# Cross attention plus gathered adapter attention, output projection and residual

A Trainium2 kernel in Tile, and a series of changes to it. Each change is traced through the code, then its result is given.

The kernel projects `x` to queries, attends to the text tokens per head, projects with `Wout`, and adds the residual `x` plus rows gathered from a second attention result `o2`. Python generators are woven together: the main line (`maxima`, `less_maxima`, `contraction`) runs beside the `Fill` queues `own`, `text` and later `again`, each advanced by estimated TensorE time. `slots` hands out `NSB + 1` = 5 large tiles for transposed `x` and for queries, `xrow` holds four row tiles of tag "x", and `ps_m` holds three PSUM tiles. TensorE instructions and the sync-queue DMAs sent through `dma` are pinned to program order, and the scheduler orders all other work by tile dependencies. Output tiles that finish before their batch's `o2` exists are parked in DRAM as `early` tiles and finished later by `completed`.

## The inputs

The reference program's inputs, by name, type and shape:

~~~text
x: float32 [2, 2048, 640]
ctx_768: float32 [2, 128, 384]
L0_xattn_Wq: float32 [640, 640]
L0_xattn_Wk: float32 [384, 640]
L0_xattn_Wv: float32 [384, 640]
L0_xattn_Wq_ca: float32 [4, 640]
L0_xattn_Wk_ca: float32 [384, 640]
L0_xattn_Wv_ca: float32 [384, 640]
L0_xattn_Wout: float32 [640, 640]
L0_xattn_b_out: float32 [640]
~~~

## The kernel

This version passes the check below.

~~~python
from contextlib import ExitStack
import concourse.bass as bass
import concourse.tile as tile
from concourse import mybir
from concourse.masks import make_identity
from concourse._compat import with_exitstack
F32 = mybir.dt.float32
AF = mybir.ActivationFunctionType
ALU = mybir.AluOpType
AX = mybir.AxisListType
P = 128
HEADS = 8
T = 4
WITHIN = "within"
class TensorInOrder:
    def __init__(self, tc):
        self.tc, self.us = tc, 0.0
    def matmul(self, out, lhsT, rhs, **kw):
        ins = self.tc.nc.tensor.matmul(out, lhsT, rhs, **kw)
        self.tc.keep_in_program_order(ins)
        n = 1
        for size in rhs.shape[1:]:
            n *= size
        if min(lhsT.shape[0], lhsT.shape[1]) <= 32:
            self.us += (n / 1.2 + 97) / 2e3
        elif min(lhsT.shape[0], lhsT.shape[1]) <= 64:
            self.us += (n / 1.2 + 54) / 1e3
        else:
            self.us += 2 * max(n / 1.2, 109) / 1e3
    def transpose(self, out, in_, ident):
        ins = self.tc.nc.tensor.transpose(out, in_, ident)
        self.tc.keep_in_program_order(ins)
        self.us += 0.109
class Fill:
    def __init__(self, done, *parts):
        self.done, self.parts, self.open, self.us = done, list(parts), False, 0.0
    def add(self, *parts):
        self.parts += parts
    def blocked(self):
        return not self.parts or any(
            not w() if callable(w) else w not in self.done
            for w in getattr(self.parts[0], "needs", ())
        )
    def step(self, pe):
        if self.blocked():
            return False
        before = pe.us
        at = next(self.parts[0], self)
        self.us += pe.us - before
        self.open = at is WITHIN
        if at is self:
            self.parts.pop(0)
        return True
class Stage:
    def __init__(self, done, what, gen, *needs):
        self.done, self.what, self.gen, self.needs = done, what, gen, needs
    def __iter__(self):
        return self
    def __next__(self):
        self.needs = ()
        try:
            return next(self.gen)
        except StopIteration:
            self.done.add(self.what)
            raise
class Slots:
    def __init__(self, done, pool, number):
        self.done, self.pool = done, pool
        self.users = [set() for _ in range(number)]
    def free(self, n):
        return lambda: sum(u <= self.done for u in self.users) >= n
    def tile(self, shape, name, users):
        at = next(i for i, u in enumerate(self.users) if u <= self.done)
        self.users[at] = set(users)
        return self.pool.tile(shape, F32, tag=f"slot{at}", name=name)
class Mix:
    def __init__(self, pe, *fills):
        self.pe, self.fills, self.at = pe, [[f, w, f.us] for f, w in fills], None
    def step(self):
        if self.at is not None and self.at.open:
            return self.at.step(self.pe)
        for f, w, us in sorted(self.fills, key=lambda x: (x[0].us - x[2]) / x[1]):
            if f.step(self.pe):
                self.at = f
                return True
        return False
    def run(self, us=None):
        while us is None or us > 0:
            before = self.pe.us
            if not self.step():
                return 0.0
            if us is not None:
                us -= self.pe.us - before
        return us
    def until(self, done, what):
        while what not in done:
            for f, _, _ in self.fills:
                if any(getattr(p, "what", None) == what for p in f.parts):
                    while self.at is not None and self.at is not f and self.at.open:
                        self.at.step(self.pe)
                    self.at = f
                    if not f.step(self.pe):
                        assert what in done or self.step(), what
                    break
            else:
                assert what in done, what
@with_exitstack
def kernel_body(
    ctx: ExitStack,
    tc: tile.TileContext,
    x: bass.AP,
    enc: bass.AP,
    Wq: bass.AP,
    Wk: bass.AP,
    Wv: bass.AP,
    Wq_ca: bass.AP,
    Wk_ca: bass.AP,
    Wv_ca: bass.AP,
    Wout: bass.AP,
    b_out: bass.AP,
    out: bass.AP,
):
    nc = tc.nc
    pe = TensorInOrder(tc)
    B, S, H = x.shape
    NTOK, CAD = enc.shape[1], enc.shape[2]
    NK = NTOK - T
    D = H // HEADS
    NCH = H // P
    NCC = CAD // P
    NST = S // P
    NSB = S // 512
    HALF = H // 2
    SCALE = float(D) ** -0.5
    NUM, DEN = CAD - 1, S - 1
    T1 = T - 1
    Y = HEADS * T1
    D2 = 2 * D
    R = D2 - P
    G = 32
    ONE = Y + T
    const = ctx.enter_context(tc.tile_pool(name="const", bufs=1))
    xrow = ctx.enter_context(tc.tile_pool(name="xrow", bufs=4))
    xqp = ctx.enter_context(tc.tile_pool(name="xqp", bufs=1))
    hbm = ctx.enter_context(tc.tile_pool(name="hbm", bufs=2, space=bass.MemoryType.DRAM))
    done = set()
    slots = Slots(done, xqp, NSB + 1)
    ps_m = ctx.enter_context(tc.tile_pool(name="ps_m", bufs=3, space=bass.MemoryType.PSUM))
    ps_a = ctx.enter_context(tc.tile_pool(name="ps_a", bufs=1, space=bass.MemoryType.PSUM))
    def dma(out, in_):
        tc.keep_in_program_order(nc.sync.dma_start(out, in_))
    matmul = pe.matmul
    transpose = pe.transpose
    ps_turns = [ps_m]
    ps_turn = [0]
    def mm_tile(name, pool=None):
        if pool is None:
            pool = ps_turns[ps_turn[0] % len(ps_turns)]
            ps_turn[0] += 1
        return pool.tile([P, 512], F32, tag="mm", name=name)
    on = ["A"]
    turn = [0]
    def evacuate(dst, src):
        turn[0] += 1
        if on[0][turn[0] % len(on[0])] == "A":
            nc.scalar.copy(dst, src)
        else:
            nc.vector.tensor_copy(dst, src)
    ident = const.tile([P, P], F32, name="ident")
    make_identity(nc, ident)
    def band(t, pattern, width, base=0):
        nc.gpsimd.memset(t, 1.0)
        nc.gpsimd.affine_select(
            out=t, in_=t, compare_op=ALU.is_ge, fill=0.0,
            base=base, pattern=pattern, channel_multiplier=1,
        )
        nc.gpsimd.affine_select(
            out=t, in_=t, compare_op=ALU.is_ge, fill=0.0,
            base=width - 1 - base, pattern=[[-a, n] for a, n in pattern], channel_multiplier=-1,
        )
    side = const.tile([P, 2], F32, name="side")
    band(side, [[-D, 2]], D)
    quarter = const.tile([P, 4], F32, name="quarter")
    band(quarter, [[-R, 4]], R)
    halves = const.tile([P, 2], F32, name="halves")
    nc.gpsimd.tensor_tensor(halves, quarter[:, :2], quarter[:, 2:], ALU.add)
    ones4 = const.tile([P, 4], F32, name="ones4")
    band(ones4, [[-G, 4]], 1, -ONE)
    ones = const.tile([P, 1], F32, name="ones")
    nc.vector.tensor_reduce(ones, ones4, AX.X, ALU.add)
    VH = 2 * R
    VR = D - VH
    side2 = const.tile([P, 2], F32, name="side2")
    band(side2, [[-VH, 2]], VH)
    eighth = const.tile([P, HEADS], F32, name="eighth")
    band(eighth, [[-VR, HEADS]], VR)
    s2f = const.tile([P, NCC, HEADS, T], F32, name="s2f")
    nc.gpsimd.memset(s2f, 0.0)
    wq_sb = const.tile([P, NCH, H], F32, name="wq_sb")
    wq4 = const.tile([P, NCH, P], F32, name="wq4")
    wout_sb = const.tile([P, NCH, H], F32, name="wout_sb")
    wyz = const.tile([P, B, 4, 2, G], F32, name="wyz")
    wyz4 = const.tile([P, B, 4, G], F32, name="wyz4")
    nc.gpsimd.memset(wyz, 0.0)
    nc.gpsimd.memset(wyz4, 0.0)
    kpad = const.tile([P, B, 3 * 4, NK], F32, name="kpad")
    vpad = [const.tile([P, HEADS, VH + 2 * VR], F32, name=f"vpad_{b}") for b in range(B)]
    y_sb = const.tile([P, NST, HEADS, G], F32, name="y_sb")
    N2 = B * HEADS * T
    w2_sb = const.tile([N2 + 1, H], F32, name="w2_sb")
    p2pad = const.tile([P, NCC, N2 + 1], F32, name="p2pad")
    cap = ctx.enter_context(tc.tile_pool(name="cap", bufs=1))
    small = ctx.enter_context(tc.tile_pool(name="small", bufs=3))
    sp_stack = ExitStack()
    sp = sp_stack.enter_context(tc.tile_pool(name="setup", bufs=1))
    ctx_sb = sp.tile([NTOK, B, CAD], F32, name="ctx_sb")
    dma(ctx_sb, enc.rearrange("b t c -> t b c"))
    wqca_sb = sp.tile([T, H], F32, name="wqca_sb")
    dma(wqca_sb, Wq_ca)
    def by_chunk(t):
        g = t.rearrange("p (c d) -> p c d", c=4)
        return g[:, :, :P], g[:, :, P:]
    def load_x(b, st, name):
        t = xrow.tile([P, H], F32, tag="x", name=f"{name}_{b}_{st}")
        dma(t, x[b, st * P : (st + 1) * P, :])
        return t
    def block_rows(name):
        return xrow.tile([P, 4 * H], F32, tag="xz", name=name, bufs=1)
    ca0 = const.tile([P, 2, CAD], F32, name="ca0")
    def load_ca(b):
        nc.gpsimd.memset(ca0, 0.0)
        for g in range(4):
            for u in range(2):
                row = G * g + Y
                nc.gpsimd.dma_start(ca0[row : row + T, u, :], enc[b, NK:, :])
    load_ca(0)
    def load_grouped(dst, w):
        dma(dst[:, :4, :], w.rearrange("(c r) n -> r c n", c=4)[:P])
        for g in range(4):
            dma(dst[R * g : R * (g + 1), 4, :], w[D2 * g + P : D2 * (g + 1), :])
    w_c = {}
    def load_w(name, w):
        w_c[name] = sp.tile([P, NCC, H], F32, tag="w", name=f"w_{name}", bufs=3)
        dma(w_c[name], w.rearrange("(c p) n -> p c n", p=P))
    rows_of = block_rows("xz").rearrange("p (k n) -> p k n", k=4)
    for st in range(4):
        most, rest = by_chunk(x[0, st * P : (st + 1) * P, :])
        t = rows_of[:, st]
        dma(t[:, : 4 * P].rearrange("p (c d) -> p c d", c=4), most)
        dma(t[:, 4 * P :].rearrange("p (g d) -> p g d", g=4), rest)
        if st == 2:
            load_grouped(wq_sb, Wq)
    load_w("kca", Wk_ca)
    load_w("k", Wk)
    def columns(t, last):
        nc.vector.tensor_copy(
            last.rearrange("p n (g d) -> p n g d", g=4),
            t.rearrange("p n (g d) -> p n g d", g=4)[:, :, :, P:],
        )
        return lambda i, c: t[:, i, D2 * c : D2 * c + P] if c < 4 else last[:, i, :]
    ctxT = sp.tile([P, NCC, B, NTOK], F32, name="ctxT")
    caT = sp.tile([P, NCC, B * T], F32, name="caT")
    wqcaT = sp.tile([P, NCH, T], F32, name="wqcaT")
    def setup_first():
        for cc in range(NCC):
            pt = mm_tile(f"pt_ctx_{cc}")
            for b in range(B):
                transpose(
                    pt[:, b * NTOK : (b + 1) * NTOK], ctx_sb[:, b, cc * P : (cc + 1) * P], ident
                )
            evacuate(ctxT[:, cc, :, :].rearrange("p b t -> p (b t)"), pt[:, : B * NTOK])
        nc.vector.tensor_copy(
            caT.rearrange("p c (b t) -> p c b t", b=B), ctxT[:, :, :, NK:]
        )
        pw = mm_tile("pt_wqca")
        rest = sp.tile([T, P], F32, name="wqca_rest")
        nc.vector.tensor_copy(rest.rearrange("p (g d) -> p g d", g=4), by_chunk(wqca_sb)[1])
        for c in range(NCH):
            src = wqca_sb[:, D2 * c : D2 * c + P] if c < 4 else rest
            transpose(pw[:, c * T : (c + 1) * T], src, ident[:T, :T])
        nc.vector.tensor_copy(wqcaT.rearrange("p c t -> p (c t)"), pw[:, : NCH * T])
        spread_yz(wqcaT.rearrange("p (c x) t -> p c x t", x=1).to_broadcast([P, NCH, B, T]), Y)
    def spread_yz(w, k0):
        k1 = k0 + w.shape[3]
        for b in range(B):
            for j in range(2):
                nc.vector.tensor_scalar(
                    wyz[:, b, :, j, k0:k1], w[:, :4, b, :], side[:, j : j + 1], None, ALU.mult
                )
                nc.vector.tensor_scalar(
                    wyz4[:, b, 2 * j + 1, k0:k1], w[:, 4, b, :], halves[:, j : j + 1], None,
                    ALU.mult,
                )
    wq_of = columns(wq_sb, wq4)
    def setup_a2():
        mask = sp.tile([P, NCH, HEADS], F32, tag="mask", name="mask")
        nc.gpsimd.memset(mask, 0.0)
        for c in range(4):
            nc.gpsimd.tensor_copy(mask[:, c, 2 * c : 2 * c + 2], side)
        nc.gpsimd.tensor_copy(mask[:, 4, :].rearrange("p (g j) -> p g j", j=2)[:, :, 1], quarter)
        kca_of = columns(w_c["kca"], sp.tile([P, NCC, P], F32, tag="w4", name="kca4"))
        p2 = mm_tile("p2_kca")
        for c in range(NCH):
            for cc in range(NCC):
                matmul(
                    p2[:, c * B * T : (c + 1) * B * T],
                    kca_of(cc, c),
                    caT[:, cc, :],
                    start=(cc == 0),
                    stop=(cc == NCC - 1),
                )
        yield 4.0
        load_w("vca", Wv_ca)
        flat = sp.tile([P, NCH, B, T], F32, name="flat_kca")
        nc.vector.tensor_copy(flat.rearrange("p c b t -> p (c b t)"), p2[:, : NCH * B * T])
        diff = sp.tile([P, NCH, B, T1], F32, name="diff_kca")
        nc.vector.tensor_tensor(
            diff, flat[:, :, :, 1:], flat[:, :, :, :1].to_broadcast([P, NCH, B, T1]), ALU.subtract
        )
        blk = sp.tile([P, NCH, B, HEADS, T1], F32, tag="blk", name="blk_kca")
        for b in range(B):
            nc.vector.tensor_tensor(
                blk[:, :, b, :, :],
                diff[:, :, b, :].unsqueeze(2).to_broadcast([P, NCH, HEADS, T1]),
                mask.unsqueeze(3).to_broadcast([P, NCH, HEADS, T1]),
                ALU.mult,
            )
        pa = mm_tile("pa2", ps_a)
        for i in range(NCH):
            wqT = sp.tile([P, NCH, P], F32, tag="wqT", name=f"wqT_{i}", bufs=2)
            for c0, c1 in ((0, 4), (4, NCH)):
                pt = mm_tile(f"pt_wq_{i}_{c0}")
                for c in range(c0, c1):
                    transpose(
                        pt[:, (c - c0) * P : (c - c0 + 1) * P],
                        wq_of(i, c),
                        ident,
                    )
                evacuate(
                    wqT[:, c0:c1, :].rearrange("p c s -> p (c s)"), pt[:, : (c1 - c0) * P]
                )
            yield 1.5
            for c in range(NCH):
                matmul(
                    pa[:, i * B * Y : (i + 1) * B * Y],
                    wqT[:, c, :],
                    blk[:, c, :, :, :].rearrange("p b h t -> p (b h t)"),
                    start=(c == 0),
                    stop=(c == NCH - 1),
                )
            yield 1.5
        spread_yz(pa[:, : NCH * B * Y].rearrange("p (i b k) -> p i b k", i=NCH, b=B), 0)
    query = const.tile([P, NST], mybir.dt.uint32, name="query")
    def setup_rows():
        STEPS = P * NUM // DEN + 1
        steps = sp.tile([P, NST, STEPS], F32, name="steps")
        nc.gpsimd.memset(steps, 1.0)
        first = sp.tile([P, NST], F32, name="first")
        for st in range(NST):
            q0 = st * P * NUM // DEN
            nc.gpsimd.memset(first[:, st : st + 1], float(q0))
            nc.gpsimd.affine_select(
                out=steps[:, st], in_=steps[:, st], compare_op=ALU.is_ge, fill=0.0,
                base=NUM * P * st - DEN * (q0 + 1), pattern=[[-DEN, STEPS]], channel_multiplier=NUM,
            )
        counted = sp.tile([P, NST], F32, name="counted")
        nc.vector.tensor_reduce(counted, steps, AX.X, ALU.add)
        nc.vector.tensor_tensor(counted, counted, first, ALU.add)
        nc.vector.tensor_copy(query, counted)
    def setup_keys():
        load_w("v", Wv)
        k_of = columns(w_c["k"], sp.tile([P, NCC, P], F32, tag="w4", name="k4"))
        for c in range(NCH):
            pk = mm_tile(f"pk_{c}")
            for cc in range(NCC):
                matmul(
                    pk[:, : B * NTOK],
                    k_of(cc, c),
                    ctxT[:, cc, :, :].rearrange("p b t -> p (b t)"),
                    start=(cc == 0),
                    stop=(cc == NCC - 1),
                )
            pk3 = pk[:, : B * NTOK].rearrange("p (b t) -> p b t", b=B)[:, :, :NK]
            for i in range(2 if c < 4 else 4):
                of = side[:, i : i + 1] if c < 4 else quarter[:, i : i + 1]
                nc.vector.tensor_scalar(kpad[:, :, 2 * c + i, :], pk3, of, None, ALU.mult)
            yield
        setup_rows()
    def setup_values():
        by_head = Wout.rearrange("(c j d) n -> j d c n", c=4, j=2)
        for j in range(2):
            dma(wout_sb[VH * j : VH * (j + 1), :4, :], by_head[j, :VH])
        for h in range(HEADS):
            dma(
                wout_sb[VR * h : VR * (h + 1), 4, :], Wout[D * h + VH : D * (h + 1), :]
            )
        dma(w2_sb[N2:, :], b_out[None, :])
        vca = sp.tile([B * T, NCH * P], F32, name="vca")
        def spread(dst, src, u):
            s4 = src.rearrange("p (h d) -> p h d", h=4)
            d4 = dst[:, 4 * u : 4 * u + 4, :]
            evacuate(d4[:, :, :VH], s4[:, :, :VH])
            for j in range(2):
                evacuate(
                    d4.rearrange("p (g j) d -> p g j d", j=2)[
                        :, :, j, VH + VR * j : VH + VR * (j + 1)
                    ],
                    s4.rearrange("p (g j) d -> p g j d", j=2)[:, :, j, VH:],
                )
        for u in range(2):
            pv = mm_tile(f"pvca_{u}")
            for cc in range(NCC):
                matmul(
                    pv[: B * T, :HALF],
                    caT[:, cc, :],
                    w_c["vca"][:, cc, u * HALF : (u + 1) * HALF],
                    start=(cc == 0),
                    stop=(cc == NCC - 1),
                )
            s4 = pv[: B * T, :HALF].rearrange("p (h d) -> p h d", h=4)
            evacuate(
                vca[:, : 4 * P].rearrange("p (h d) -> p h d", d=VH)[:, 4 * u : 4 * u + 4],
                s4[:, :, :VH],
            )
            evacuate(
                vca[:, 4 * P :].rearrange("p (h d) -> p h d", d=VR)[:, 4 * u : 4 * u + 4],
                s4[:, :, VH:],
            )
            yield
        pt = mm_tile("pt_vca")
        for c in range(NCH):
            transpose(
                pt[:, c * B * T : (c + 1) * B * T], vca[:, c * P : (c + 1) * P],
                ident[: B * T, : B * T],
            )
        vcaT = sp.tile([P, NCH, B, T], F32, name="vcaT")
        evacuate(vcaT.rearrange("p c b t -> p (c b t)"), pt[:, : NCH * B * T])
        mask = sp.tile([P, NCH, HEADS], F32, tag="mask", name="mask_v")
        nc.gpsimd.memset(mask, 0.0)
        for c in range(4):
            nc.gpsimd.tensor_copy(mask[:, c, 2 * c : 2 * c + 2], side2)
        nc.gpsimd.tensor_copy(mask[:, 4, :], eighth)
        blk = sp.tile([P, NCH, B, HEADS, T], F32, tag="blk", name="blk_vca")
        for b in range(B):
            nc.vector.tensor_tensor(
                blk[:, :, b, :, :],
                vcaT[:, :, b, :].unsqueeze(2).to_broadcast([P, NCH, HEADS, T]),
                mask.unsqueeze(3).to_broadcast([P, NCH, HEADS, T]),
                ALU.mult,
            )
        yield
        for b in range(B):
            nc.gpsimd.memset(vpad[b], 0.0)
            for u in range(2):
                pv = mm_tile(f"pv_{b}_{u}")
                for cc in range(NCC):
                    matmul(
                        pv[:, :HALF],
                        ctxT[:, cc, b, :],
                        w_c["v"][:, cc, u * HALF : (u + 1) * HALF],
                        start=(cc == 0),
                        stop=(cc == NCC - 1),
                    )
                spread(vpad[b][:NK], pv[:NK, :HALF], u)
                yield
        for u in range(2):
            pw = mm_tile(f"pw2_{u}")
            for c in range(NCH):
                matmul(
                    pw[:N2, :HALF],
                    blk[:, c, :, :, :].rearrange("p b h t -> p (b h t)"),
                    wout_sb[:, c, u * HALF : (u + 1) * HALF],
                    start=(c == 0), stop=(c == NCH - 1),
                )
            evacuate(w2_sb[:N2, u * HALF : (u + 1) * HALF], pw[:N2, :HALF])
            yield
    late = ExitStack()
    pools = {}
    def open_late():
        for name, bufs in (("ea", 2), ("prod", 1), ("e", 2), ("ht", 5), ("eb", 1), ("pT", 1)):
            pools[name] = late.enter_context(tc.tile_pool(name=f"p_{name}", bufs=bufs))
    xt = {}
    blocks = [(b, sb) for b in range(B) for sb in range(NSB)]
    yz_of, o2_of, q_of, e_of, pT_of, xr_of, early_of = {}, {}, {}, {}, {}, {}, {}
    whole = set()
    def x_tile(b, sb, again):
        users = [] if again else [("yz", b, sb)]
        users += [("q", b, sb)] if again or b == 0 else []
        t = slots.tile([P, 4, NCH, P], f"xt_{b}_{sb}", users)
        for kind in ("q",) if again else ("q", "yz") if b == 0 else ("yz",):
            xt[kind, b, sb] = t
        return t
    def x_first():
        t = x_tile(0, 0, False)
        flat = t.rearrange("p k c s -> p (k c s)")
        for n in range(4 * NCH):
            k, c = divmod(n, NCH)
            if n % 4 == 0:
                pt = mm_tile(f"pt_x_{n // 4}")
            transpose(
                pt[:, n % 4 * P : (n % 4 + 1) * P], rows_of[:, k, c * P : (c + 1) * P], ident
            )
            if n % 4 == 3:
                evacuate(flat[:, (n - 3) * P : (n + 1) * P], pt)
    def x_block(b, sb, again=False):
        t = x_tile(b, sb, again)
        xi = block_rows(f"xi_{b}_{sb}")
        most = xi[:, : 4 * 4 * P].rearrange("p (c r a) -> p c r a", c=4, a=R)
        rest = xi[:, 4 * 4 * P :].rearrange("p (r a) -> p r a", a=R)
        v = x[b, 512 * sb : 512 * (sb + 1), :].rearrange("(r s) (c d) -> s c r d", s=R, c=4)
        for i in range(4):
            rows = slice(R * i, R * (i + 1))
            dma(most[rows], v[:, :, :, R * i : R * (i + 1)])
            dma(rest[rows], v[:, i, :, P:])
        for k in range(4):
            nc.vector.transpose(
                t[:, k, :4], most[:, :, 4 * k : 4 * (k + 1)].rearrange("p c r a -> p c (r a)")
            )
        nc.vector.transpose(t[:, :, 4], rest.rearrange("p (k r) a -> p k (r a)", k=4))
        yield
    def yz_block(b, sb):
        t = xt["yz", b, sb]
        yz = yz_of[b, sb] = cap.tile([P, 2, 512], F32, tag="yz", name=f"yz_{b}_{sb}", bufs=NSB + 1)
        ps = [mm_tile(f"pyz_{b}_{sb}_{u}") for u in range(2)]
        for c in range(4):
            half = slice(2 * G * (c % 2), 2 * G * (c % 2 + 1))
            matmul(
                ps[c // 2][half, :], wyz[:, b, c, :, :].rearrange("p j k -> p (j k)"), t[:, :, c, :],
                start=True, stop=False, skip_group_check=True,
            )
        for u in range(2):
            half = slice(2 * R * u, 2 * R * (u + 1))
            matmul(
                ps[u], wyz4[half, b, :, :].rearrange("p g k -> p (g k)"), t[half, :, 4, :],
                start=False, stop=True, skip_group_check=True,
            )
        for u in range(2):
            nc.scalar.activation(yz[:, u, :], ps[u], AF.Identity, bias=ones)
        yield
        for u in range(2):
            py = mm_tile(f"pt_y_{b}_{sb}_{u}")
            for k in range(4):
                transpose(py[:, k * P : (k + 1) * P], yz[:, u, k * P : (k + 1) * P], ident)
            evacuate(
                y_sb[:, 4 * sb : 4 * sb + 4, 4 * u : 4 * u + 4, :].rearrange("p s g k -> p s (g k)"),
                py.rearrange("p (s k) -> p s k", s=4),
            )
            yield
    def maxima(b, sq, mx, sb, gap):
        yz = yz_of[b, sb]
        for ct in range(NCC):
            for u in range(2):
                q4 = sq.tile([P, 4, 512], F32, tag="sq", name=f"s1_{b}_{sb}_{ct}_{u}")
                for g in range(4):
                    matmul(
                        q4[:, g, :],
                        ca0[G * g : G * (g + 1), u, ct * P : (ct + 1) * P],
                        yz[G * g : G * (g + 1), u, :],
                        start=True,
                        stop=True,
                    )
                nc.vector.tensor_reduce(mx[:, ct, u, :, sb], q4, AX.X, ALU.max)
                yield gap
                if (ct, u) == (1, 0):
                    done.add(("half", b, sb))
    def less_maxima(b, mx):
        mt = pools["ea"].tile([P, NCC, 2, P], F32, tag="ea", name=f"mt_{b}")
        nc.gpsimd.memset(mt, 0.0)
        mt_cols = mt.rearrange("p a j (g k) -> p (a j) g k", k=32)[:, :, :, ONE]
        nc.vector.tensor_reduce(mt_cols, mx.rearrange("p a j g s -> p (a j) g s"), AX.X, ALU.max)
        yield 1.0
        for j in range(2):
            pm = mm_tile(f"pm_{b}_{j}")
            for ct in range(NCC):
                transpose(pm[:, ct * P : (ct + 1) * P], mt[:, ct, j, :], ident)
            nc.vector.tensor_tensor(ca0[:, j, :], ca0[:, j, :], pm[:, :CAD], ALU.subtract)
        yield 1.0
    def contraction(b, sq, gap):
        prod = pools["prod"].tile([P, NCC, 2, 4, Y], F32, tag="prod", name=f"prod_{b}")
        nc.gpsimd.memset(p2pad, 0.0)
        nc.gpsimd.memset(p2pad[:, :, N2:], 1.0)
        for j in range(2):
            acc = mm_tile(f"acc_{b}_{j}", ps_a)
            def contract(st, e):
                for g in range(4):
                    matmul(
                        acc[32 * g : 32 * (g + 1), :CAD],
                        y_sb[:, st, 4 * j + g, :],
                        e[:, g, :],
                        start=(st == 0),
                        stop=(st == NST - 1),
                    )
            last = None
            for st in range(NST):
                q4 = sq.tile([P, 4, 512], F32, tag="sq", name=f"s2_{b}_{j}_{st}")
                for g in range(4):
                    matmul(
                        q4[:, g, :CAD],
                        yz_of[b, st // 4][G * g : G * (g + 1), j, st % 4 * P : (st % 4 + 1) * P],
                        ca0[G * g : G * (g + 1), j, :],
                        start=True,
                        stop=True,
                    )
                e = pools["ea"].tile([P, 4, CAD], F32, tag="ea", name=f"ea_{b}_{j}_{st}")
                nc.scalar.activation(e, q4[:, :, :CAD], AF.Exp, scale=SCALE)
                if last is not None:
                    contract(st - 1, last)
                last = e
                yield gap
            contract(NST - 1, last)
            accs = pools["ea"].tile([P, 4, CAD], F32, tag="ea", name=f"accs_{b}_{j}")[:, 0, :]
            nc.scalar.copy(accs, acc[:, :CAD])
            yield 1.2
            pt = mm_tile(f"pt_acc_{b}_{j}")
            for ct in range(NCC):
                transpose(pt[:, ct * P : (ct + 1) * P], accs[:, ct * P : (ct + 1) * P], ident)
            p4 = pt[:, :CAD].rearrange("p (a g k) -> p a g k", a=NCC, g=4)
            r = small.tile([P, NCC, 4], F32, tag="r1", name=f"r1_{b}_{j}")
            nc.vector.reciprocal(r, p4[:, :, :, ONE])
            nc.vector.tensor_tensor(
                prod[:, :, j, :, :], p4[:, :, :, :Y],
                r.unsqueeze(3).to_broadcast([P, NCC, 4, Y]), ALU.mult,
            )
            yield 0.0
        if b + 1 < B:
            load_ca(b + 1)
        for ct in range(NCC):
            nc.vector.tensor_reduce(
                s2f[:, ct, :, 1:],
                prod[:, ct, :, :, :].rearrange("p j g (h t) -> p h t (j g)", t=T1),
                AX.X, ALU.add,
            )
        N = NCC * HEADS
        s2 = s2f.rearrange("p a h t -> p (a h) t")
        m2 = small.tile([P, N], F32, tag="m2", name=f"m2_{b}", bufs=1)
        nc.vector.tensor_reduce(m2, s2, AX.X, ALU.max)
        p2 = small.tile([P, N, T], F32, tag="p2", name=f"p2_{b}", bufs=1)
        nc.vector.tensor_tensor(p2, s2, m2.unsqueeze(2).to_broadcast([P, N, T]), ALU.subtract)
        nc.scalar.activation(p2, p2, AF.Exp, scale=SCALE)
        r2 = small.tile([P, N], F32, tag="r2", name=f"r2_{b}", bufs=1)
        nc.vector.tensor_reduce(r2, p2, AX.X, ALU.add)
        nc.vector.reciprocal(r2, r2)
        n2 = b * HEADS * T
        nc.vector.tensor_tensor(
            p2pad[:, :, n2 : n2 + HEADS * T].rearrange("p a (h t) -> p a h t", t=T), p2.rearrange("p (a h) t -> p a h t", a=NCC),
            r2.rearrange("p (a h) -> p a h", a=NCC).unsqueeze(3).to_broadcast([P, NCC, HEADS, T]),
            ALU.mult,
        )
        yield 8.0
        pt = mm_tile(f"pt_p2_{b}")
        for ct in range(NCC):
            transpose(
                pt[: N2 + 1, ct * P : (ct + 1) * P], p2pad[:, ct], ident,
            )
        p2T = pools["ea"].tile([P, 4, CAD], F32, tag="ea", name=f"p2T_{b}")[: N2 + 1, 0, :]
        nc.scalar.copy(p2T, pt[: N2 + 1, :CAD])
        yield 1.5
        o2_of[b] = hbm.tile([CAD, H], F32, tag=f"o2_{b}", name=f"o2_{b}", bufs=1)
        for ct in range(NCC):
            o2 = pools["ea"].tile([P, 4, CAD], F32, tag="ea", name=f"o2_{b}_{ct}")
            o2 = o2.rearrange("p g k -> p (g k)")[:, :H]
            for u in range(2):
                cols = slice(u * HALF, (u + 1) * HALF)
                po = mm_tile(f"po2_{b}_{ct}_{u}")
                matmul(
                    po[:, :HALF], p2T[:, ct * P : (ct + 1) * P], w2_sb[:, cols],
                    start=True, stop=True,
                )
                evacuate(o2[:, cols], po[:, :HALF])
            dma(o2_of[b][ct * P : (ct + 1) * P, :], o2)
            yield 1.5
        done.add(("o2", b))
    def room(n):
        q_of[n] = slots.tile([P, NCH, 512], f"q_{n}", [("s", 2 * n), ("s", 2 * n + 1)])
        yield from ()
    def queries(n, chunks):
        t = xt["q", *blocks[n]]
        if n not in q_of:
            yield from room(n)
        for c in chunks:
            pq = mm_tile(f"pq_{n}_{c}")
            for i in range(NCH):
                matmul(
                    pq, wq_of(i, c), t[:, :, i, :],
                    start=(i == 0), stop=(i == NCH - 1),
                )
                if i < NCH - 1:
                    yield WITHIN
            evacuate(q_of[n][:, c, :], pq)
            yield
    def tiles(m):
        b, m = divmod(m, NST // 2)
        return [(b, 2 * m + k) for k in range(2)]
    def scores(m):
        q = q_of[m // 2]
        for b, st in tiles(m):
            rows = slice(st % 4 * P, (st % 4 + 1) * P)
            e = pools["e"].tile([P, HEADS, NTOK], F32, tag="e", name=f"p_{b}_{st}")
            for u in range(2):
                sc = mm_tile(f"sc_{b}_{st}_{u}")
                for i, c in enumerate((2 * u, 2 * u + 1, 4)):
                    to = sc[:, : 4 * NK].rearrange("p (i j k) -> p i j k", i=2, j=2)
                    n0 = 2 * c if c < 4 else 2 * (4 + u)
                    matmul(
                        to[:, i, :, :] if c < 4 else to[:, :, 1, :],
                        q[:, c, rows],
                        kpad[:, b, n0 : n0 + 2, :],
                        start=(i == 0),
                        stop=(i == 2),
                        skip_group_check=True,
                    )
                s4 = sc[:, : 4 * NK].rearrange("p (h k) -> p h k", k=NK)
                m = small.tile([P, 4], F32, tag="m", name=f"m_{b}_{st}_{u}")
                nc.vector.tensor_reduce(m, s4, AX.X, ALU.max)
                nc.vector.tensor_tensor(
                    e[:, 4 * u : 4 * u + 4, :NK], s4,
                    m.unsqueeze(2).to_broadcast([P, 4, NK]), ALU.subtract,
                )
                if u == 0:
                    yield
            et = e[:, :, :NK]
            nc.scalar.activation(et, et, AF.Exp, scale=SCALE)
            nc.gpsimd.memset(e[:, :, NK:], 0.0)
            r = small.tile([P, HEADS], F32, tag="r", name=f"r_{b}_{st}")
            nc.vector.tensor_reduce(r, et, AX.X, ALU.add)
            nc.vector.reciprocal(r, r)
            nc.gpsimd.tensor_tensor(et, et, r.unsqueeze(2).to_broadcast([P, HEADS, NK]), ALU.mult)
            e_of[b, st] = e
            yield
    def turned(m):
        eb = pools["eb"].tile([P, 4, 2, HEADS, R], F32, tag="eb", name=f"eb_{m}")
        for k, at in enumerate(tiles(m)):
            nc.vector.transpose(eb[:, :, k], e_of.pop(at).rearrange("p h (j b) -> p j h b", j=4))
        kept = hbm.tile([P, 4, 2 * HEADS * R], F32, tag="hbm", name=f"kept_{m}")
        dma(kept, eb.rearrange("p j k h a -> p j (k h a)"))
        for _ in range(3):
            yield
        pT = pT_of[m] = pools["pT"].tile([P, 4, 2, HEADS, R], F32, tag="pT", name=f"pT_{m}")
        by_keys = kept.rearrange("(i b) j n -> j b i n", i=4)
        for j in range(4):
            dma(pT[R * j : R * (j + 1)].rearrange("p i k h a -> p i (k h a)"), by_keys[j])
        yield
    def residual(m):
        xr_of[m] = [load_x(b, st, "xo") for b, st in tiles(m)]
        yield
        yield
        if ("o2", tiles(m)[0][0]) in done:
            for t, at in zip(xr_of[m], tiles(m)):
                add_second(t, *at)
            whole.add(m)
        yield
    def values(m):
        N = 2 * P
        b = tiles(m)[0][0]
        xr = xr_of.pop(m)
        pT = pT_of.pop(m)
        hsT = []
        for c0, n in ((0, 2), (2, 2), (4, 1)):
            ph = mm_tile(f"ph_{m}_{c0}")
            for k in range(n):
                for h in (2 * (c0 + k), 2 * (c0 + k) + 1) if c0 < 4 else ():
                    half = slice(VH * (h % 2), VH * (h % 2 + 1))
                    matmul(
                        ph[half, k * N : (k + 1) * N], vpad[b][:, h, :VH], pT[:, :, :, h, :].rearrange("p i k a -> p k i a"),
                        start=True, stop=True, skip_group_check=True,
                    )
            for h in (0, 2, 4, 6, 1, 3, 5, 7) if c0 == 4 else ():
                quarter = slice(R * (h // 2), R * (h // 2 + 1))
                matmul(
                    ph[quarter, :N], vpad[b][:, h, VH:], pT[:, :, :, h, :].rearrange("p i k a -> p k i a"),
                    start=(h % 2 == 0), stop=(h % 2 == 1), skip_group_check=True,
                )
            t = pools["ht"].tile([P, n * N], F32, tag=f"ht{n}", name=f"hsT_{m}_{c0}", bufs=2)
            evacuate(t, ph[:, : n * N])
            hsT += [t[:, k * N : (k + 1) * N] for k in range(n)]
            yield
        for k, (b, st) in enumerate(tiles(m)):
            rows = slice(k * P, (k + 1) * P)
            for u in range(2):
                cols = slice(u * HALF, (u + 1) * HALF)
                po = mm_tile(f"po_{b}_{st}_{u}")
                for c in range(NCH):
                    matmul(
                        po[:, :HALF], hsT[c][:, rows], wout_sb[:, c, cols],
                        start=(c == 0), stop=(c == NCH - 1),
                    )
                    if c == 2:
                        yield WITHIN
                nc.vector.tensor_tensor(xr[k][:, cols], xr[k][:, cols], po[:, :HALF], ALU.add)
                yield
            if ("o2", b) in done:
                if m not in whole:
                    add_second(xr[k], b, st)
                dma(out[b, st * P : (st + 1) * P, :], xr[k])
            else:
                early_of[b, st] = hbm.tile([P, H], F32, tag="early", name=f"early_{b}_{st}", bufs=8)
                dma(early_of[b, st], xr[k])
    def add_second(t, b, st):
        nc.gpsimd.indirect_dma_start(
            out=t, out_offset=None, in_=o2_of[b],
            in_offset=bass.IndirectOffsetOnAxis(ap=query[:, st : st + 1], axis=0),
            compute_op=ALU.add,
        )
    def completed(b, st):
        t = pools["ea"].tile([P, 4, CAD], F32, tag="ea", name=f"xe_{b}_{st}")
        t = t.rearrange("p g k -> p (g k)")[:, :H]
        dma(t, early_of.pop((b, st)))
        add_second(t, b, st)
        dma(out[b, st * P : (st + 1) * P, :], t)
        yield
    def stage(what, gen, *needs):
        return Stage(done, what, gen, *needs)
    def together(*live):
        live = list(live)
        while live:
            for g in list(live):
                at = WITHIN
                while at is WITHIN:
                    at = next(g, live)
                    if at is live:
                        live.remove(g)
                    else:
                        yield at
    def chain(*parts):
        for p in parts:
            yield from p
    def weave(main, fill):
        due = 0.0
        for gap in main:
            due = fill.run(due + gap)
    mx_of = {}
    sq_stack = ExitStack()
    sq = sq_stack.enter_context(tc.tile_pool(name="ps_sq", bufs=1, space=bass.MemoryType.PSUM))
    units = B * NST // 2
    def begin(b):
        mx_of[b] = small.tile([P, NCC, 2, 4, NSB], F32, tag="mx", name=f"mx_{b}", bufs=1)
    def ahead(m):
        parts, needs, more = [], [], []
        if m + 1 < units:
            more = [turned(m + 1), residual(m + 1)]
        if m + 2 < units:
            parts.append(stage(("s", m + 2), scores(m + 2)))
        n = m // 2 + 2
        if NSB <= n < len(blocks):
            if m % 2 == 0:
                parts.insert(0, room(n))
                parts.append(queries(n, (0, 1, 2)))
                needs += [("again", *blocks[n]), slots.free(1)]
            else:
                parts.append(stage(("q", *blocks[n]), queries(n, (3, 4))))
        return stage(("t", m), together(*more, chain(*parts), values(m)), *needs)
    setup_first()
    begin(0)
    x_first()
    def adapter_stages(kind, b, sb, *needs):
        gen = x_block(b, sb) if kind == "x" else yz_block(b, sb)
        return stage((kind, b, sb), gen, *needs)
    def early(n):
        needs = [("x", *blocks[n])] if n else []
        return stage(("q", *blocks[n]), queries(n, range(NCH)), slots.free(1), *needs)
    own = Fill(
        done,
        adapter_stages("x", 0, 1),
        stage("keys", setup_keys()),
        adapter_stages("yz", 0, 1, ("half", 0, 0)),
        adapter_stages("x", 0, 2),
        stage("values", setup_values()),
        adapter_stages("yz", 0, 2, ("half", 0, 1)),
        adapter_stages("x", 0, 3),
        adapter_stages("yz", 0, 3, ("half", 0, 2)),
    )
    text = Fill(done, *[early(n) for n in range(NSB)])
    Mix(pe, (text, 1)).run(5.0)
    fill = Mix(pe, (own, 1), (text, 1))
    weave(setup_a2(), fill)
    own.parts.insert(0, adapter_stages("yz", 0, 0))
    for sb in range(NSB):
        fill.until(done, ("yz", 0, sb))
        weave(maxima(0, sq, mx_of[0], sb, 3.0), fill)
    fill.until(done, "values")
    sp_stack.close()
    open_late()
    text.add(
        stage(("s", 0), scores(0)), stage("turned", together(turned(0), residual(0))),
        stage(("s", 1), scores(1)),
        *[ahead(m) for m in range(units)],
    )
    weave(less_maxima(0, mx_of[0]), fill)
    ps_turns[:] = [ps_m]
    on[0] = "D"
    own.add(adapter_stages("x", 1, 0, slots.free(1), ("q", *blocks[NSB - 1])))
    weave(contraction(0, sq, 2.0), fill)
    begin(1)
    on[0] = "A"
    ps_turns[:] = [ps_m, ps_m, ps_m, ps_a]
    own.add(adapter_stages("yz", 1, 0), *[stage("early", completed(*at)) for at in early_of])
    for sb in range(1, NSB):
        own.add(
            adapter_stages("x", 1, sb, slots.free(1)),
            adapter_stages("yz", 1, sb, ("half", 1, sb - 1)),
        )
    again = Fill(
        done,
        *[
            stage(("again", 1, sb), x_block(1, sb, True), slots.free(2), ("t", 2 * sb + 2))
            for sb in range(NSB)
        ],
    )
    fill = Mix(pe, (own, 1), (text, 1), (again, 1))
    for sb in range(NSB):
        fill.until(done, ("yz", 1, sb))
        weave(maxima(1, sq, mx_of[1], sb, 4.8), fill)
    weave(less_maxima(1, mx_of[1]), fill)
    ps_turns[:] = [ps_m]
    on[0] = "AD"
    weave(contraction(1, sq, 2.0), fill)
    own.add(*[stage("early", completed(*at)) for at in early_of])
    sq_stack.close()
    ps_rest = ctx.enter_context(tc.tile_pool(name="ps_r", bufs=4, space=bass.MemoryType.PSUM))
    ps_turns[:] = [ps_m, ps_m, ps_m, ps_a, ps_rest, ps_rest, ps_rest, ps_rest]
    fill.run()
    assert not own.parts and not text.parts and not again.parts
    late.close()
_INS = [
    "x", "ctx_768", "L0_xattn_Wq", "L0_xattn_Wk", "L0_xattn_Wv", "L0_xattn_Wq_ca",
    "L0_xattn_Wk_ca", "L0_xattn_Wv_ca", "L0_xattn_Wout", "L0_xattn_b_out",
]
_OUTS = [((2, 2048, 640), "float32")]
def kernel(**inputs):
    import numpy as _np
    import concourse.bacc as _bacc
    import concourse.tile as _tile
    from concourse import mybir as _mybir
    from concourse.bass_utils import run_bass_kernel_spmd as _run
    nc = _bacc.Bacc("TRN2", target_bir_lowering=False, num_devices=1)
    arrays, args = {}, []
    for name in _INS:
        a = _np.ascontiguousarray(inputs[name])
        arrays[f"in_{name}_dram"] = a
        args.append(nc.dram_tensor(f"in_{name}_dram", a.shape, _mybir.dt.from_np(a.dtype), kind="ExternalInput").ap())
    for i, (shape, dtype) in enumerate(_OUTS):
        dt = _mybir.dt.from_np(_np.dtype(dtype))
        args.append(nc.dram_tensor(f"out_{i}_dram", shape, dt, kind="ExternalOutput").ap())
    with _tile.TileContext(nc) as tc:
        kernel_body(tc, *args)
    r = _run(nc, [arrays], core_ids=[0])
    got = tuple(r.results[0][f"out_{i}_dram"] for i in range(len(_OUTS)))
    return got[0]
~~~

## The check

Each version is built for the chip and then run in the instruction-level simulator with its race detector on. The run must end, and the outputs must be finite and agree with the reference within bounds. A version can fail by a data race (a PSUM bank conflict among them), a semaphore race, a deadlock, NaN or inf, wrong values, a read of memory that it has not written, or a refusal by the build. The simulator fills memory that was never written with NaN and refuses most reads of bytes that still belong to an earlier tile. Tile gives a tile its slot at its first write; tiles of one tag take their slots in the order in which the code first writes them, while other ready work may be reordered; a deadlock over slots is found when the kernel is built.

## Change 1, to the kernel above

~~~diff
--- before.py
+++ after.py
@@ -213,6 +213,22 @@
     small = ctx.enter_context(tc.tile_pool(name="small", bufs=3))
     sp_stack = ExitStack()
     sp = sp_stack.enter_context(tc.tile_pool(name="setup", bufs=1))
+    STEPS = P * NUM // DEN + 1
+    steps = sp.tile([P, NST, STEPS], F32, name="steps")
+    nc.gpsimd.memset(steps, 1.0)
+    first = sp.tile([P, NST], F32, name="first")
+    for st in range(NST):
+        q0 = st * P * NUM // DEN
+        nc.vector.memset(first[:, st : st + 1], float(q0))
+        nc.gpsimd.affine_select(
+            out=steps[:, st], in_=steps[:, st], compare_op=ALU.is_ge, fill=0.0,
+            base=NUM * P * st - DEN * (q0 + 1), pattern=[[-DEN, STEPS]], channel_multiplier=NUM,
+        )
+    counted = sp.tile([P, NST], F32, name="counted")
+    nc.vector.tensor_reduce(counted, steps, AX.X, ALU.add)
+    nc.vector.tensor_tensor(counted, counted, first, ALU.add)
+    query = const.tile([P, NST], mybir.dt.uint32, name="query")
+    nc.vector.tensor_copy(query, counted)
     ctx_sb = sp.tile([NTOK, B, CAD], F32, name="ctx_sb")
     dma(ctx_sb, enc.rearrange("b t c -> t b c"))
     wqca_sb = sp.tile([T, H], F32, name="wqca_sb")
@@ -350,23 +366,6 @@
                 )
             yield 1.5
         spread_yz(pa[:, : NCH * B * Y].rearrange("p (i b k) -> p i b k", i=NCH, b=B), 0)
-    query = const.tile([P, NST], mybir.dt.uint32, name="query")
-    def setup_rows():
-        STEPS = P * NUM // DEN + 1
-        steps = sp.tile([P, NST, STEPS], F32, name="steps")
-        nc.gpsimd.memset(steps, 1.0)
-        first = sp.tile([P, NST], F32, name="first")
-        for st in range(NST):
-            q0 = st * P * NUM // DEN
-            nc.gpsimd.memset(first[:, st : st + 1], float(q0))
-            nc.gpsimd.affine_select(
-                out=steps[:, st], in_=steps[:, st], compare_op=ALU.is_ge, fill=0.0,
-                base=NUM * P * st - DEN * (q0 + 1), pattern=[[-DEN, STEPS]], channel_multiplier=NUM,
-            )
-        counted = sp.tile([P, NST], F32, name="counted")
-        nc.vector.tensor_reduce(counted, steps, AX.X, ALU.add)
-        nc.vector.tensor_tensor(counted, counted, first, ALU.add)
-        nc.vector.tensor_copy(query, counted)
     def setup_keys():
         load_w("v", Wv)
         k_of = columns(w_c["k"], sp.tile([P, NCC, P], F32, tag="w4", name="k4"))
@@ -385,7 +384,6 @@
                 of = side[:, i : i + 1] if c < 4 else quarter[:, i : i + 1]
                 nc.vector.tensor_scalar(kpad[:, :, 2 * c + i, :], pk3, of, None, ALU.mult)
             yield
-        setup_rows()
     def setup_values():
         by_head = Wout.rearrange("(c j d) n -> j d c n", c=4, j=2)
         for j in range(2):
@@ -577,8 +575,6 @@
         yield 1.0
     def contraction(b, sq, gap):
         prod = pools["prod"].tile([P, NCC, 2, 4, Y], F32, tag="prod", name=f"prod_{b}")
-        nc.gpsimd.memset(p2pad, 0.0)
-        nc.gpsimd.memset(p2pad[:, :, N2:], 1.0)
         for j in range(2):
             acc = mm_tile(f"acc_{b}_{j}", ps_a)
             def contract(st, e):
@@ -640,14 +636,16 @@
         r2 = small.tile([P, N], F32, tag="r2", name=f"r2_{b}", bufs=1)
         nc.vector.tensor_reduce(r2, p2, AX.X, ALU.add)
         nc.vector.reciprocal(r2, r2)
+        nc.gpsimd.memset(p2pad, 0.0)
+        nc.gpsimd.memset(p2pad[:, :, N2:], 1.0)
         n2 = b * HEADS * T
         nc.vector.tensor_tensor(
             p2pad[:, :, n2 : n2 + HEADS * T].rearrange("p a (h t) -> p a h t", t=T), p2.rearrange("p (a h) t -> p a h t", a=NCC),
             r2.rearrange("p (a h) -> p a h", a=NCC).unsqueeze(3).to_broadcast([P, NCC, HEADS, T]),
             ALU.mult,
         )
-        yield 8.0
         pt = mm_tile(f"pt_p2_{b}")
+        yield 3.0
         for ct in range(NCC):
             transpose(
                 pt[: N2 + 1, ct * P : (ct + 1) * P], p2pad[:, ct], ident,
@@ -657,8 +655,7 @@
         yield 1.5
         o2_of[b] = hbm.tile([CAD, H], F32, tag=f"o2_{b}", name=f"o2_{b}", bufs=1)
         for ct in range(NCC):
-            o2 = pools["ea"].tile([P, 4, CAD], F32, tag="ea", name=f"o2_{b}_{ct}")
-            o2 = o2.rearrange("p g k -> p (g k)")[:, :H]
+            o2 = xrow.tile([P, H], F32, tag="x", name=f"o2_{b}_{ct}")
             for u in range(2):
                 cols = slice(u * HALF, (u + 1) * HALF)
                 po = mm_tile(f"po2_{b}_{ct}_{u}")
@@ -802,8 +799,7 @@
             compute_op=ALU.add,
         )
     def completed(b, st):
-        t = pools["ea"].tile([P, 4, CAD], F32, tag="ea", name=f"xe_{b}_{st}")
-        t = t.rearrange("p g k -> p (g k)")[:, :H]
+        t = xrow.tile([P, H], F32, tag="x", name=f"xe_{b}_{st}")
         dma(t, early_of.pop((b, st)))
         add_second(t, b, st)
         dma(out[b, st * P : (st + 1) * P, :], t)
@@ -899,13 +895,7 @@
             adapter_stages("x", 1, sb, slots.free(1)),
             adapter_stages("yz", 1, sb, ("half", 1, sb - 1)),
         )
-    again = Fill(
-        done,
-        *[
-            stage(("again", 1, sb), x_block(1, sb, True), slots.free(2), ("t", 2 * sb + 2))
-            for sb in range(NSB)
-        ],
-    )
+    again = Fill(done, *[stage(("again", 1, sb), x_block(1, sb, True), slots.free(2)) for sb in range(NSB)])
     fill = Mix(pe, (own, 1), (text, 1), (again, 1))
     for sb in range(NSB):
         fill.until(done, ("yz", 1, sb))
~~~

The change builds `query` at the start, moves the `p2pad` memsets later, shortens a gap, drops the `("t", 2 * sb + 2)` need of `again`, and takes `o2` and `xe` from `xrow` tag "x". Two things are to be checked: whether `again` leaves `slots` enough for the other stages, and whether each `o2` and `xe` tile gets one of four slots without waiting on later-ordered work.

`again` takes one of `NSB + 1` = 5 slots only under `slots.free(2)`, which leaves one for an `x` stage or `room`. The `Fill` is also built only after `contraction(0, sq, 2.0)`.

Pool `xrow` has four slots for tag "x". In stage `("t", m)`, `residual(m + 1)` loads two tiles in the first round while the two of `values(m)` stay live; the first of these is stored only in the sixth round. The first `o2` copy is emitted inside that span, as a fifth tile. All four holders are freed by stores emitted later, and `dma` pins those on the sync queue behind the store of `o2` into `o2_of[b]`, which needs that copy. The circle is closed.

`ps_m` jams with it: two `po2` tiles wait for their copies, and a `po` tile stopped at `yield WITHIN` holds the third slot, its remaining matmuls pinned behind the next `po2` matmul. `completed` has the same inversion, but its stages are added after `contraction(0, sq, 2.0)`.

Verdict: it deadlocks.

Result: the version deadlocked.

~~~text
DeadlockException: Deadlock detected!
Tile o2_0_0_1800 (needed by I-1803, InstTensorCopy from kernel.py::168) is waiting for a slot of tag 'x' of pool 'xrow' (bufs=4); all of that tag's slots are held by xo_0_4_1411, xo_0_5_1413, xo_0_6_1634, xo_0_7_1636.
Tile po2_0_1_0_1815 (needed by I-1816, InstMatmult from kernel.py::19) is waiting for a slot of tag 'mm' of pool 'ps_m' (bufs=3); all of that tag's slots are held by po2_0_0_0_1801, po2_0_0_1_1804, po_0_5_0_1810.
If the tiles on a line above must be live at the same time, raise bufs= for their tag or give some of them another tag.
  line 934, in kernel: with _tile.TileContext(nc) as tc:
~~~

## Change 2, to the kernel above

~~~diff
--- before.py
+++ after.py
@@ -213,6 +213,22 @@
     small = ctx.enter_context(tc.tile_pool(name="small", bufs=3))
     sp_stack = ExitStack()
     sp = sp_stack.enter_context(tc.tile_pool(name="setup", bufs=1))
+    STEPS = P * NUM // DEN + 1
+    steps = sp.tile([P, NST, STEPS], F32, name="steps")
+    nc.gpsimd.memset(steps, 1.0)
+    first = sp.tile([P, NST], F32, name="first")
+    for st in range(NST):
+        q0 = st * P * NUM // DEN
+        nc.vector.memset(first[:, st : st + 1], float(q0))
+        nc.gpsimd.affine_select(
+            out=steps[:, st], in_=steps[:, st], compare_op=ALU.is_ge, fill=0.0,
+            base=NUM * P * st - DEN * (q0 + 1), pattern=[[-DEN, STEPS]], channel_multiplier=NUM,
+        )
+    counted = sp.tile([P, NST], F32, name="counted")
+    nc.vector.tensor_reduce(counted, steps, AX.X, ALU.add)
+    nc.vector.tensor_tensor(counted, counted, first, ALU.add)
+    query = const.tile([P, NST], mybir.dt.uint32, name="query")
+    nc.vector.tensor_copy(query, counted)
     ctx_sb = sp.tile([NTOK, B, CAD], F32, name="ctx_sb")
     dma(ctx_sb, enc.rearrange("b t c -> t b c"))
     wqca_sb = sp.tile([T, H], F32, name="wqca_sb")
@@ -350,23 +366,6 @@
                 )
             yield 1.5
         spread_yz(pa[:, : NCH * B * Y].rearrange("p (i b k) -> p i b k", i=NCH, b=B), 0)
-    query = const.tile([P, NST], mybir.dt.uint32, name="query")
-    def setup_rows():
-        STEPS = P * NUM // DEN + 1
-        steps = sp.tile([P, NST, STEPS], F32, name="steps")
-        nc.gpsimd.memset(steps, 1.0)
-        first = sp.tile([P, NST], F32, name="first")
-        for st in range(NST):
-            q0 = st * P * NUM // DEN
-            nc.gpsimd.memset(first[:, st : st + 1], float(q0))
-            nc.gpsimd.affine_select(
-                out=steps[:, st], in_=steps[:, st], compare_op=ALU.is_ge, fill=0.0,
-                base=NUM * P * st - DEN * (q0 + 1), pattern=[[-DEN, STEPS]], channel_multiplier=NUM,
-            )
-        counted = sp.tile([P, NST], F32, name="counted")
-        nc.vector.tensor_reduce(counted, steps, AX.X, ALU.add)
-        nc.vector.tensor_tensor(counted, counted, first, ALU.add)
-        nc.vector.tensor_copy(query, counted)
     def setup_keys():
         load_w("v", Wv)
         k_of = columns(w_c["k"], sp.tile([P, NCC, P], F32, tag="w4", name="k4"))
@@ -385,7 +384,6 @@
                 of = side[:, i : i + 1] if c < 4 else quarter[:, i : i + 1]
                 nc.vector.tensor_scalar(kpad[:, :, 2 * c + i, :], pk3, of, None, ALU.mult)
             yield
-        setup_rows()
     def setup_values():
         by_head = Wout.rearrange("(c j d) n -> j d c n", c=4, j=2)
         for j in range(2):
@@ -577,8 +575,6 @@
         yield 1.0
     def contraction(b, sq, gap):
         prod = pools["prod"].tile([P, NCC, 2, 4, Y], F32, tag="prod", name=f"prod_{b}")
-        nc.gpsimd.memset(p2pad, 0.0)
-        nc.gpsimd.memset(p2pad[:, :, N2:], 1.0)
         for j in range(2):
             acc = mm_tile(f"acc_{b}_{j}", ps_a)
             def contract(st, e):
@@ -640,14 +636,16 @@
         r2 = small.tile([P, N], F32, tag="r2", name=f"r2_{b}", bufs=1)
         nc.vector.tensor_reduce(r2, p2, AX.X, ALU.add)
         nc.vector.reciprocal(r2, r2)
+        nc.gpsimd.memset(p2pad, 0.0)
+        nc.gpsimd.memset(p2pad[:, :, N2:], 1.0)
         n2 = b * HEADS * T
         nc.vector.tensor_tensor(
             p2pad[:, :, n2 : n2 + HEADS * T].rearrange("p a (h t) -> p a h t", t=T), p2.rearrange("p (a h) t -> p a h t", a=NCC),
             r2.rearrange("p (a h) -> p a h", a=NCC).unsqueeze(3).to_broadcast([P, NCC, HEADS, T]),
             ALU.mult,
         )
-        yield 8.0
         pt = mm_tile(f"pt_p2_{b}")
+        yield 3.0
         for ct in range(NCC):
             transpose(
                 pt[: N2 + 1, ct * P : (ct + 1) * P], p2pad[:, ct], ident,
@@ -802,8 +800,7 @@
             compute_op=ALU.add,
         )
     def completed(b, st):
-        t = pools["ea"].tile([P, 4, CAD], F32, tag="ea", name=f"xe_{b}_{st}")
-        t = t.rearrange("p g k -> p (g k)")[:, :H]
+        t = xrow.tile([P, H], F32, tag="x", name=f"xe_{b}_{st}")
         dma(t, early_of.pop((b, st)))
         add_second(t, b, st)
         dma(out[b, st * P : (st + 1) * P, :], t)
@@ -899,13 +896,7 @@
             adapter_stages("x", 1, sb, slots.free(1)),
             adapter_stages("yz", 1, sb, ("half", 1, sb - 1)),
         )
-    again = Fill(
-        done,
-        *[
-            stage(("again", 1, sb), x_block(1, sb, True), slots.free(2), ("t", 2 * sb + 2))
-            for sb in range(NSB)
-        ],
-    )
+    again = Fill(done, *[stage(("again", 1, sb), x_block(1, sb, True), slots.free(2)) for sb in range(NSB)])
     fill = Mix(pe, (own, 1), (text, 1), (again, 1))
     for sb in range(NSB):
         fill.until(done, ("yz", 1, sb))
~~~

The change builds `query` at the start, moves the `p2pad` memsets later, shortens a gap, drops the `("t", 2 * sb + 2)` need of `again`, and takes the tile of `completed` from `xrow` tag "x". Two things are to be checked: whether each `xe` tile gets a slot without waiting on stores ordered after its load, and whether `again` leaves `slots` enough for the other stages.

`stage("early", completed(*at))` carries no needs and issues no matmul, so nothing ties it to a unit boundary of `text`. In stage `("t", m)`, `residual(m + 1)` loads two "x" tiles in the first round, while the two tiles of `values(m)` live until their stores. The first store comes in the sixth round, so for 13.7 of the 19.0 µs that `pe.us` counts for a unit without queries all four `xrow` slots are taken.

`own` reaches the first `completed` inside that span. Its `dma(t, early_of.pop((b, st)))` is the first write of a fifth tile and needs a slot. Two holders wait for the stores of `values(m)` and two for those of `values(m + 1)`. All four stores are emitted after this load, and `dma` pins them behind it on the sync queue. The load waits for a store and every such store waits for the load.

`again` is no part of this: `slots.free(2)` leaves one of the five `slots` tiles free, and `slots` belongs to `xqp`.

Verdict: it deadlocks.

Result: the version deadlocked.

~~~text
DeadlockException: Deadlock detected!
Tile xe_0_0_1941 (needed by I-1942, InstDMACopy from kernel.py::151) is waiting for a slot of tag 'x' of pool 'xrow' (bufs=4); all of that tag's slots are held by xo_0_6_1634, xo_0_7_1636, xo_0_8_1909, xo_0_9_1911.
If the tiles on a line above must be live at the same time, raise bufs= for their tag or give some of them another tag.
  line 935, in kernel: with _tile.TileContext(nc) as tc:
~~~

## Change 3, to the kernel above

~~~diff
--- before.py
+++ after.py
@@ -213,6 +213,22 @@
     small = ctx.enter_context(tc.tile_pool(name="small", bufs=3))
     sp_stack = ExitStack()
     sp = sp_stack.enter_context(tc.tile_pool(name="setup", bufs=1))
+    STEPS = P * NUM // DEN + 1
+    steps = sp.tile([P, NST, STEPS], F32, name="steps")
+    nc.gpsimd.memset(steps, 1.0)
+    first = sp.tile([P, NST], F32, name="first")
+    for st in range(NST):
+        q0 = st * P * NUM // DEN
+        nc.vector.memset(first[:, st : st + 1], float(q0))
+        nc.gpsimd.affine_select(
+            out=steps[:, st], in_=steps[:, st], compare_op=ALU.is_ge, fill=0.0,
+            base=NUM * P * st - DEN * (q0 + 1), pattern=[[-DEN, STEPS]], channel_multiplier=NUM,
+        )
+    counted = sp.tile([P, NST], F32, name="counted")
+    nc.vector.tensor_reduce(counted, steps, AX.X, ALU.add)
+    nc.vector.tensor_tensor(counted, counted, first, ALU.add)
+    query = const.tile([P, NST], mybir.dt.uint32, name="query")
+    nc.vector.tensor_copy(query, counted)
     ctx_sb = sp.tile([NTOK, B, CAD], F32, name="ctx_sb")
     dma(ctx_sb, enc.rearrange("b t c -> t b c"))
     wqca_sb = sp.tile([T, H], F32, name="wqca_sb")
@@ -350,23 +366,6 @@
                 )
             yield 1.5
         spread_yz(pa[:, : NCH * B * Y].rearrange("p (i b k) -> p i b k", i=NCH, b=B), 0)
-    query = const.tile([P, NST], mybir.dt.uint32, name="query")
-    def setup_rows():
-        STEPS = P * NUM // DEN + 1
-        steps = sp.tile([P, NST, STEPS], F32, name="steps")
-        nc.gpsimd.memset(steps, 1.0)
-        first = sp.tile([P, NST], F32, name="first")
-        for st in range(NST):
-            q0 = st * P * NUM // DEN
-            nc.gpsimd.memset(first[:, st : st + 1], float(q0))
-            nc.gpsimd.affine_select(
-                out=steps[:, st], in_=steps[:, st], compare_op=ALU.is_ge, fill=0.0,
-                base=NUM * P * st - DEN * (q0 + 1), pattern=[[-DEN, STEPS]], channel_multiplier=NUM,
-            )
-        counted = sp.tile([P, NST], F32, name="counted")
-        nc.vector.tensor_reduce(counted, steps, AX.X, ALU.add)
-        nc.vector.tensor_tensor(counted, counted, first, ALU.add)
-        nc.vector.tensor_copy(query, counted)
     def setup_keys():
         load_w("v", Wv)
         k_of = columns(w_c["k"], sp.tile([P, NCC, P], F32, tag="w4", name="k4"))
@@ -385,7 +384,6 @@
                 of = side[:, i : i + 1] if c < 4 else quarter[:, i : i + 1]
                 nc.vector.tensor_scalar(kpad[:, :, 2 * c + i, :], pk3, of, None, ALU.mult)
             yield
-        setup_rows()
     def setup_values():
         by_head = Wout.rearrange("(c j d) n -> j d c n", c=4, j=2)
         for j in range(2):
@@ -577,8 +575,6 @@
         yield 1.0
     def contraction(b, sq, gap):
         prod = pools["prod"].tile([P, NCC, 2, 4, Y], F32, tag="prod", name=f"prod_{b}")
-        nc.gpsimd.memset(p2pad, 0.0)
-        nc.gpsimd.memset(p2pad[:, :, N2:], 1.0)
         for j in range(2):
             acc = mm_tile(f"acc_{b}_{j}", ps_a)
             def contract(st, e):
@@ -640,14 +636,16 @@
         r2 = small.tile([P, N], F32, tag="r2", name=f"r2_{b}", bufs=1)
         nc.vector.tensor_reduce(r2, p2, AX.X, ALU.add)
         nc.vector.reciprocal(r2, r2)
+        nc.gpsimd.memset(p2pad, 0.0)
+        nc.gpsimd.memset(p2pad[:, :, N2:], 1.0)
         n2 = b * HEADS * T
         nc.vector.tensor_tensor(
             p2pad[:, :, n2 : n2 + HEADS * T].rearrange("p a (h t) -> p a h t", t=T), p2.rearrange("p (a h) t -> p a h t", a=NCC),
             r2.rearrange("p (a h) -> p a h", a=NCC).unsqueeze(3).to_broadcast([P, NCC, HEADS, T]),
             ALU.mult,
         )
-        yield 8.0
         pt = mm_tile(f"pt_p2_{b}")
+        yield 3.0
         for ct in range(NCC):
             transpose(
                 pt[: N2 + 1, ct * P : (ct + 1) * P], p2pad[:, ct], ident,
@@ -899,13 +897,7 @@
             adapter_stages("x", 1, sb, slots.free(1)),
             adapter_stages("yz", 1, sb, ("half", 1, sb - 1)),
         )
-    again = Fill(
-        done,
-        *[
-            stage(("again", 1, sb), x_block(1, sb, True), slots.free(2), ("t", 2 * sb + 2))
-            for sb in range(NSB)
-        ],
-    )
+    again = Fill(done, *[stage(("again", 1, sb), x_block(1, sb, True), slots.free(2)) for sb in range(NSB)])
     fill = Mix(pe, (own, 1), (text, 1), (again, 1))
     for sb in range(NSB):
         fill.until(done, ("yz", 1, sb))
~~~

The change builds `query` during setup, moves the `p2pad` memsets to just before its columns are written, names `pt` before a shorter gap, and drops the `("t", 2 * sb + 2)` need of `again`. Two things are to be checked: whether `again` under `slots.free(2)` alone leaves tiles for the `x` stages and `room`, and whether `p2pad` holds its zeros, ones and batch columns when transposed.

`slots` holds `NSB + 1` = 5 tiles, and `again` takes one only when two are free, so one is left. An `x` tile of batch 1 has the single user `("yz", 1, sb)`, which waits at most for the main line's `half` mark and not for `text`; `own` runs `x` and `yz` in turn, so one such tile at most is out, and it returns. When `text` reaches an even unit m from 4 to 10, scores through m + 1 are done, so only query tile m/2 + 1 is held. If its `again` tile is missing, at most two slots are held and three are free. If it is loaded, the slot left over serves `room`, and units m and m + 1 then return two slots.

`p2pad` is zeroed whole, column `N2` = 64 is set to one, and 32 columns from `n2` (0 or 32) are written, all before the transposes read 65 columns. Tile dependencies keep batch 1's memset after batch 0's transposes. `pt` is only named before the gap; its slot comes at the first transpose.

Verdict: it passes the check.

Result: the version passed the check.

## Change 4, on top of change 3

~~~diff
--- before.py
+++ after.py
@@ -774,6 +774,11 @@
             yield
         for k, (b, st) in enumerate(tiles(m)):
             rows = slice(k * P, (k + 1) * P)
+            if k == 0:
+                xr.append(load_x(b, st + 1, "xo"))
+            whole = ("o2", b) in done
+            if whole:
+                add_second(xr[k], b, st)
             for u in range(2):
                 cols = slice(u * HALF, (u + 1) * HALF)
                 po = mm_tile(f"po_{b}_{st}_{u}")
@@ -787,12 +792,12 @@
                 nc.vector.tensor_tensor(xr[k][:, cols], xr[k][:, cols], po[:, :HALF], ALU.add)
                 yield
             if ("o2", b) in done:
-                if m not in whole:
+                if not whole:
                     add_second(xr[k], b, st)
-                dma(out[b, st * P : (st + 1) * P, :], xr[k])
+                nc.sync.dma_start(out[b, st * P : (st + 1) * P, :], xr[k])
             else:
                 early_of[b, st] = hbm.tile([P, H], F32, tag="early", name=f"early_{b}_{st}", bufs=8)
-                dma(early_of[b, st], xr[k])
+                nc.sync.dma_start(early_of[b, st], xr[k])
     def add_second(t, b, st):
         nc.gpsimd.indirect_dma_start(
             out=t, out_offset=None, in_=o2_of[b],
@@ -800,11 +805,10 @@
             compute_op=ALU.add,
         )
     def completed(b, st):
-        t = pools["ea"].tile([P, 4, CAD], F32, tag="ea", name=f"xe_{b}_{st}")
-        t = t.rearrange("p g k -> p (g k)")[:, :H]
-        dma(t, early_of.pop((b, st)))
+        t = xrow.tile([P, H], F32, tag="x", name=f"xe_{b}_{st}")
+        nc.sync.dma_start(t, early_of.pop((b, st)))
         add_second(t, b, st)
-        dma(out[b, st * P : (st + 1) * P, :], t)
+        nc.sync.dma_start(out[b, st * P : (st + 1) * P, :], t)
         yield
     def stage(what, gen, *needs):
         return Stage(done, what, gen, *needs)
~~~

The change makes `values` load another row tile and add `o2` rows before its projection, moves `completed` to `xrow`, and issues several row DMAs without `keep_in_program_order`. Two things are to be checked: whether `residual` and `values` together add the `o2` rows exactly once per output tile, and whether the `xrow` tag "x" tiles all get slots without waiting on work ordered after them.

`residual(m)` still calls `add_second` and `whole.add(m)` when `("o2", b)` is in `done`. In `values`, the new `whole = ("o2", b) in done` is a local name that hides that set. Take unit 5. Its residual runs inside stage `("t", 4)`, which needs `("again", 1, 0)`, and `again` is built only after `contraction(0, sq, 2.0)` has ended with `done.add(("o2", b))`. So `residual(5)` adds the rows of `o2` to tiles (0, 10) and (0, 11). `values(5)` then finds its local `whole` true and calls `add_second` on both again. The gather uses `compute_op=ALU.add`, so `out` receives x plus the projection plus twice the `o2` row. Every later unit whose residual finds `o2` done is treated alike.

The added `load_x` becomes `xr[2]`, which the loop over two tiles never reads. Stores and the `xe` transfers now use plain `nc.sync.dma_start`, so the stores that free "x" slots are not pinned behind a waiting load. The doubled rows are what the comparison meets.

Verdict: it gives wrong values.

Result: the version gave wrong values.

~~~text
output 0 (2, 2048, 640): relative error 1.404e-01 (under 2e-2 is asked for); farthest at (1, 1078, 466): -0.8902509212493896 for -0.15204185247421265
~~~
